# A change to a kernel

A Trainium2 kernel in raw Bass. Each change is traced through the code before it is run; then its result is given, and at the end why.

## The inputs

The reference program's inputs, by name, type and shape:

~~~text
x: float32 [6250, 256]
src: int32 [100000]
dst: int32 [100000]
L0_gnn_W_w: float32 [256, 256]
L0_gnn_W_b: float32 [256]
L0_gnn_a_w: float32 [512]
L0_gnn_a_b: float32 [1]
L0_mix_Wq: float32 [256, 256]
L0_mix_bq: float32 [256]
L0_mix_Wk: float32 [256, 256]
L0_mix_bk: float32 [256]
L0_mix_Wv: float32 [256, 256]
L0_mix_bv: float32 [256]
L0_mix_Wo: float32 [256, 256]
L0_mix_bo: float32 [256]
L0_mix_W1: float32 [256, 1024]
L0_mix_b1: float32 [1024]
L0_mix_W2: float32 [1024, 256]
L0_mix_b2: float32 [256]
L0_mix_ln1_g: float32 [256]
L0_mix_ln1_b: float32 [256]
L0_mix_ln2_g: float32 [256]
L0_mix_ln2_b: float32 [256]
L0_ffn_router_w1: float32 [256, 128]
L0_ffn_router_b1: float32 [128]
L0_ffn_router_w2: float32 [128, 6]
L0_ffn_router_b2: float32 [6]
L0_ffn_expert_w1: float32 [6, 256, 256]
L0_ffn_expert_b1: float32 [6, 256]
L0_ffn_expert_w2: float32 [6, 256, 256]
L0_ffn_expert_b2: float32 [6, 256]
L0_ffn_expert_w3: float32 [6, 256, 256]
L0_ffn_expert_b3: float32 [6, 256]
~~~

## The kernel

This version passes the check below. Parts that the changes do not touch are left out, as marked.

~~~python
import concourse.bass as bass
from concourse import mybir
from contextlib import ExitStack
F32 = mybir.dt.float32
I32 = mybir.dt.int32
U32 = mybir.dt.uint32
ALU = mybir.AluOpType
ACT = mybir.ActivationFunctionType
AX = mybir.AxisListType
N, D, E = 6250, 256, 100000
R = 125
RW = R + 1
# ... lines 13 to 23 left out
FF, RH, NX = 1024, 128, 6
# ... lines 25 to 35 left out
MR = 256
MT = (2 * N - NX) // MR + NX
REG = -(-N // MR) * MR
ROWS = NX * REG + MR
MW = D + NX + 2
RB6 = 6
# ... lines 42 to 44 left out
    it, per, j = step
# ... lines 46 to 54 left out
    for it in range(2):
# ... lines 56 to 60 left out
    for it in range(NC // 2 - 1, NC // 2 + 1):
# ... lines 62 to 64 left out
    def step(it, h, slot, now=True):
# ... lines 66 to 82 left out
def gps_kernel(nc, x, src, dst, gW, gWb, ga, gab, Wq, bq, Wk, bk, Wv, bv, Wo, bo, W1, b1, W2, b2,
# ... lines 84 to 86 left out
    moe_rows = nc.dram_tensor("moe_rows", [ROWS, MW], F32, kind="Internal").ap()
    slots = nc.dram_tensor("sorted_slots", [SLOTS, 2], I32, kind="Internal").ap()
    with ExitStack() as ctx:
        def sb(name, shape, dt=F32):
            return ctx.enter_context(nc.sbuf_tensor(name, shape, dt))
        def sem(name):
            return ctx.enter_context(nc.semaphore(name))
        bank = [ctx.enter_context(nc.psum_tensor(f"bank{i}", [128, 512], F32)) for i in range(8)]
# ... lines 95 to 115 left out
            def take(*shape):
                n = 1
                for s in shape:
                    n *= s
                a = area[:, place[0]:place[0] + n]
                place[0] += n
                assert place[0] <= AREA, place[0]
                if len(shape) == 2:
                    a = a.rearrange("p (a b) -> p a b", a=shape[0])
                if len(shape) == 3:
                    a = a.rearrange("p (a b c) -> p a b c", a=shape[0], b=shape[1])
                return a
            take.place = place
            return take
        take = carve(0)
# ... lines 131 to 171 left out
        def norm_in(dve, c, k, bias):
            mine = m_ln[k]
            dve.wait_ge(mine, at(c, 4, 1))
            nc.vector.tensor_tensor(y1[0:R, k, :, :], y1[0:R, k, :, :], bias[0:R, :].unsqueeze(1).to_broadcast([R, 2, D]), ALU.add).then_inc(mine, 1)
# ... lines 176 to 197 left out
        def root(act, c, k):
            act.wait_ge(m_va[k], at(c, 1, 1))
            wait(act, m_x1 if k == 0 else m_y, at(c))
            nc.scalar.activation(lv[0:R, k, :], mv[0:R, k, :, 1], ACT.Ln, bias=eps[0:R, :]).then_inc(m_lv[k], 1)
            act.wait_ge(m_lv[k], at(c, 1, 1))
            nc.scalar.activation(rs[0:R, k, :], lv[0:R, k, :], ACT.Exp, scale=-0.5).then_inc(m_rs[k], 1)
        def rows(t):
            return xn[:, bass.ds(t, 1), :].rearrange("p a b -> p (a b)")
# ... lines 206 to 300 left out
        with nc.Block() as block:
            @block.sync
            def _(sp):
                last = E - (L - 1) * COLS
                for arr, to in ((src, srci), (dst, dsti)):
                    for a, b in ((0, 112), (112, L - 1)):
                        sp.dma_start(to[a:b, :], arr[a * COLS:b * COLS].rearrange("(p c) -> p c", c=COLS)).then_inc(edges_in, 16)
                    sp.dma_start(to[L - 1:L, 0:last], arr[(L - 1) * COLS:E].rearrange("(p c) -> p c", p=1)).then_inc(edges_in, 16)
                for i in range(NC):
                    sp.dma_start(xn[:, 2 * i:2 * i + 2, :],
                                 x[CH * i:CH * (i + 1), :].rearrange("(t p) d -> p t d", p=R)).then_inc(x_in, 16)
                with sp.Fori(0, NC) as it:
                    for j in range(2):
                        t = (it, 2, j)
                        sp.wait_ge(p_row, at(t, 1, 1))
                        sp.dma_start(table[bass.ds(at(t, R), R), :], whs[0:R, j, :]).then_inc(p_out[j], 16)
                for j in range(2):
                    sp.wait_ge(p_out[j], 16 * NC)
                def store(c, j):
                    sp.wait_ge(m_x1, at(c, 1, 1))
                    sp.dma_start(x1_rows[bass.ds(at(c, R), R), :], x1[0:R, j, :, :].rearrange("p t d -> p (t d)")).then_inc(x1_out[j], 16)
                attention(lambda: None, lambda c, j, left: store(c, j), sp)
                for j in range(2):
                    sp.wait_ge(x1_out[j], 16 * (NC // 2 + 1 - j))
            @block.gpsimd
            def _(g):
                empty = area[:, 0:2 * SLOTS // 128].rearrange("p (s k) -> p s k", k=2)
                g.iota(empty[:, :, 0:1].bitcast(I32), pattern=[[1, SLOTS // 128], [0, 1]], base=0, channel_multiplier=SPREAD).then_inc(const_step, 1)
# ... lines 329 to 331 left out
                g.iota(iota_row[:, :], pattern=[[1, RW]], base=0, channel_multiplier=0, allow_small_or_imprecise_dtypes=True)
                g.iota(iota_blk[:, :], pattern=[[1, NT]], base=0, channel_multiplier=0, allow_small_or_imprecise_dtypes=True)
                g.iota(iota_g[:, :], pattern=[[1, NG]], base=0, channel_multiplier=0, allow_small_or_imprecise_dtypes=True)
                g.iota(iota8[:, :], pattern=[[1, 8]], base=0, channel_multiplier=0, allow_small_or_imprecise_dtypes=True)
# ... lines 336 to 338 left out
                g.affine_select(out=ident[:, :], in_=ident[:, :], compare_op=ALU.not_equal, fill=1.0, base=0,
                                pattern=[[-1, 128]], channel_multiplier=1)
                g.wait_ge(prefilled, 16)
                g.affine_select(out=tri, in_=ones[:, :], compare_op=ALU.is_gt, fill=0.0, base=0,
                                pattern=[[1, 128]], channel_multiplier=-1)
                heads = diag_mask.rearrange("p (h e) -> p h e", h=4)
                g.affine_select(out=heads, in_=ones[:, :].rearrange("p (h e) -> p h e", h=4), compare_op=ALU.is_ge,
                                fill=0.0, base=0, pattern=[[-HD, 4], [0, HD]], channel_multiplier=1).then_inc(const_step, 1)
                g.wait_ge(const_step, 5)
                g.affine_select(out=heads, in_=heads, compare_op=ALU.is_ge, fill=0.0, base=HD - 1,
# ... lines 349 to 359 left out
                def scatter(it, first):
                    for s in range(2):
# ... lines 362 to 365 left out
                        g.tensor_copy(stage_pos[:, s, :], posi[:, bass.ds(col, STAGE)])
                        g.tensor_copy(stage_pay[:, s, :, :], pay[:, bass.ds(col, STAGE), :]).then_inc(staged, 1)
                        g.wait_ge(staged, it * 2 + s + 1)
                        hold(g)
                        for c in range(STAGE):
                            g.indirect_dma_start(out=slots, out_offset=bass.IndirectOffsetOnAxis(ap=stage_pos[:, s, c:c + 1], axis=0),
# ... lines 372 to 379 left out
            def _(dve):
# ... lines 381 to 404 left out
                with dve.Fori(0, NT // FEW) as a:
# ... lines 406 to 410 left out
                    V.tensor_copy(tot[:, bass.ds(a * FEW, FEW)], few_tots).then_inc(count_step, 1)
# ... lines 412 to 428 left out
                def scan(b, j):
                    dve.wait_ge(mask_ready, at(b, 1, 1))
                    wait(dve, placed, at(b, 1, -1))
                    V.tensor_tensor_scan(cums[j % 2], onesl, masks[j % 5], off[:, bass.ds(at(b), 1)], ALU.mult, ALU.add).then_inc(scanned, 1)
# ... lines 433 to 450 left out
                with dve.Fori(0, NT) as t:
                    V.bn_stats(sts[:, bass.ds(t, 1), :].rearrange("p a b -> p (a b)"),
                               xn[:, bass.ds(t, 1), :].rearrange("p a b -> p (a b)")).then_inc(ln_step, 1)
# ... lines 454 to 465 left out
                def normalise(t, j):
                    wait(dve, p_tp, at(t, 1, -1))
                    V.tensor_scalar(xs[0:R, 0, j, :], rows(at(t)), mvs[:, bass.ds(at(t), 1), 0], rstd_all[:, bass.ds(at(t), 1)],
                                    ALU.subtract, ALU.mult).then_inc(xn_ready, 1)
                def proj(t, j):
# ... lines 471 to 485 left out
                    V.tensor_copy(fd[:, bass.ds(at(t), 1)], whs[0:R, j, D:D + 1])
                    V.tensor_copy(fr[:, bass.ds(at(t), 1)], fr_one[0:R, j:j + 1]).then_inc(p_wh, 1)
# ... lines 488 to 532 left out
                def prepare(c, j):
                    for r in range(2):
                        t = at(c, 2, r)
                        last_p = V.tensor_scalar(xs[0:R, j, r, :], rows(t), mvs[:, bass.ds(t, 1), 0], rstd_all[:, bass.ds(t, 1)],
# ... lines 537 to 554 left out
            def _(act):
                A = nc.scalar
# ... lines 557 to 561 left out
                for a, b in ((0, per // 2), (per // 2, per)):
                    act.dma_start(moe_rows.rearrange("(p r) c -> p r c", p=128)[:, a:b, :],
                                  blank.unsqueeze(1).to_broadcast([128, b - a, MW])).then_inc(blanked, 16)
                act.wait_ge(count_step, 3 * NT // FEW)
                def mask(it, h):
                    for j in range(2):
                        b = (it, SOME, h + j)
                        wait(act, mask_ready, at(b, 1, -1))
                        A.activation(dists[j % 2], blk, ACT.Abs, bias=iota_blk[:, bass.ds(at(b), 1)], scale=-1.0).then_inc(mask_dist, 1)
                    for j in range(2):
# ... lines 572 to 574 left out
                        A.activation(masks[(h + j) % 5], dists[j % 2], ACT.Relu, bias=ones[:, 0:1], scale=-1.0).then_inc(mask_ready, 1)
# ... lines 576 to 581 left out
                A.activation(rstd_all[:, :], mvs[:, :, 1], ACT.Sqrt, bias=eps[0:R, :]).then_inc(sd_ready, 1)
                A.preload_act_table_set("natural_log_exp_and_others")
                def proj(t, j):
                    act.wait_ge(p_tp, at(t, 1, 1))
                    wait(act, p_wk, at(t, 1, -1))
                    A.copy(xnT[:, j, :, 0:R], bank[j][:, 0:2 * R].rearrange("p (k n) -> p k n", k=2)).then_inc(p_tc, 1)
                def keys(t, j):
                    act.wait_ge(p_kb, at(t, 1, 1))
                    wait(act, p_kv, at(t, 1, -1))
                    A.activation(ke[0:R, j, :], kb[0:R, j, :], ACT.Exp)
                    A.activation(kr[0:R, j, :], kb[0:R, j, :], ACT.Relu).then_inc(p_ke, 1)
# ... lines 593 to 601 left out
                def attend_in(c, j):
                    act.wait_ge(m_xt, at(c, 1, 1))
                    wait(act, m_q, at(c, 1, -1))
                    A.copy(xnT[:, j, :, :], bank[XB][:, 0:2 * CH].rearrange("p (k n) -> p k n", k=2)).then_inc(m_xc, 1)
                def attend_q(c, j):
                    act.wait_ge(m_q, at(c, 1, 1))
                    wait(act, m_phi, at(c))
                    for m in range(2):
                        A.activation(qe[:, m, :], bank[QB][:, m * CH:(m + 1) * CH], ACT.Exp, bias=bias_q[:, m:m + 1])
                    for m in range(2):
                        last = A.activation(qr[:, m, :], bank[QB][:, m * CH:(m + 1) * CH], ACT.Relu, bias=bias_q[:, m:m + 1])
                    last.then_inc(m_qa, 1)
                def denominators(c):
                    act.wait_ge(m_nd, at(c, 1, 1))
                    wait(act, m_o, at(c))
                    A.activation(att, bank[DEN][:, 0:2 * CH].rearrange("p (m n) -> p m n", m=2), ACT.Identity,
                                 bias=small[:, :]).then_inc(m_den, 1)
# ... lines 619 to 719 left out
        take = carve(graph)
# ... lines 721 to 754 left out
        with nc.Block() as block:
            @block.sync
            def _(sp):
                def load(s, j):
                    if j % 2 == 0:
                        wait(sp, a_s, at(s, 1, 2 - RG))
                        sp.dma_start(payi[:, j % RG:j % RG + 2, :, :].rearrange("p g t k -> p g (t k)"),
                                     slots[bass.ds(at(s, GS), 2 * GS), :].rearrange("(g p t) k -> p g (t k)", g=2, t=GT)).then_inc(pay_in[j % RG // 2], 16)
                def load_x1(c, j):
                    wait(sp, m_ln[1], at(c, 4, -7))
                    sp.dma_start(x1[0:R, j, :, :].rearrange("p t d -> p (t d)"), x1_rows[bass.ds(at(c, R), R), :]).then_inc(x1_in[j], 16)
# ... lines 766 to 770 left out
                together(sp, [(0, load)], feed)
            @block.gpsimd
            def _(g):
                last_node = g.to_reg(N - 1)
                def gather(s, j):
# ... lines 776 to 779 left out
                    for t in range(GT):
                        g.indirect_dma_start(out=gath[:, j % RG, t, :], out_offset=None, in_=table,
                                             in_offset=bass.IndirectOffsetOnAxis(ap=payi[:, j % RG, t, 0:1], axis=0),
# ... lines 783 to 785 left out
            def _(dve):
# ... lines 787 to 790 left out
                blocks = [dve.alloc_register(f"block{i}") for i in range(4)]
                def block_of(j):
                    return dve.snap(blocks[j % 4], min_val=0, max_val=NT - 1)
# ... lines 794 to 807 left out
                def group_peak(s, j):
# ... lines 809 to 811 left out
                    dve.reg_load(blocks[j % 4], group_block[0:1, bass.ds(at(s), 1)])
# ... lines 813 to 815 left out
                    V.tensor_copy(frm[0:R, b, 0:1], fr[:, bass.ds(r, 1)])
                def row_score(s, j):
# ... lines 818 to 820 left out
                    V.tensor_tensor(gt[0:R, b:b + 1], gmax[0:R, b:b + 1], fr_c[:, bass.ds(r, 1)], ALU.add).then_inc(d_m, 1)
# ... lines 822 to 825 left out
                def new_max(s, j):
# ... lines 827 to 830 left out
                    V.tensor_tensor(frm[0:R, b, 1:2], gl[0:R, b:b + 1], mrun[0:R, bass.ds(r, 1)], ALU.max).then_inc(d_m, 1)
                def old_less_new(s, j):
# ... lines 833 to 836 left out
                    V.tensor_tensor(gd[0:R, b:b + 1], mrun[0:R, bass.ds(r, 1)], frm[0:R, b, 1:2], ALU.subtract).then_inc(d_m, 1)
                def keep_max(s, j):
# ... lines 839 to 842 left out
                    V.tensor_copy(mrun[0:R, bass.ds(r, 1)], frm[0:R, b, 1:2]).then_inc(d_frm, 1)
# ... lines 844 to 862 left out
                def gather_up(s, j):
# ... lines 864 to 868 left out
                    row = acc[:, bass.ds(r, 1), :].rearrange("p a b -> p (a b)")
# ... lines 870 to 876 left out
                def feed_norm(c, j):
                    norm_out(dve, c, 1, y1[0:R, 1, :, :], g2, be2).then_inc(m_y, 1)
                    dve.wait_ge(m_y, at(c, 1, 1))
                    both_rows = xn[:, bass.ds(at(c, 2), 2), :]
# ... lines 881 to 892 left out
            def _(act):
                A = nc.scalar
                A.preload_act_table_set("natural_log_exp_and_others")
                def spread(s, j):
# ... lines 897 to 899 left out
                    A.activation(hot[0:R, b, :], bank[XT[j % 2]][0:R, :], ACT.Sign).then_inc(a_hot, 1)
                def rescale(s, j):
# ... lines 902 to 904 left out
                    A.activation(alpha[0:R, j % 5:j % 5 + 1], gd[0:R, b:b + 1], ACT.Exp).then_inc(a_alpha, 1)
                def apart(s, j):
# ... lines 907 to 909 left out
                    for t in range(GT):
                        last = A.activation(dist[:, b, t, :], iota_row[:, :], ACT.Abs, bias=payr[:, j % RG, t, 1:2], scale=-1.0)
                    last.then_inc(a_dist, 1)
                def weigh(s, j):
# ... lines 914 to 917 left out
                    for t in range(GT):
                        last = A.activation(sm[:, b, t, :], dist[:, b, t, :], ACT.Exp, bias=e4[:, b, t:t + 1], scale=-10000.0)
                    last.then_inc(a_s, 1)
                def feed_in(c, j):
                    act.wait_ge(m_t1, at(c, 1, 1))
                    wait(act, m_h, at(c, 4))
                    A.copy(x1T, bank[TB][:, 0:2 * CH].rearrange("p (k n) -> p k n", k=2)).then_inc(m_tc1, 1)
                def hidden(c, p):
                    act.wait_ge(m_h, at(c, 4, p + 1))
                    wait(act, m_ff, at(c))
                    for i in range(2):
                        f = 2 * p + i
                        last = A.activation(hT[:, f, :], bank[HB[p % 2]][:, i * CH:(i + 1) * CH], ACT.Relu, bias=bias_1[:, f:f + 1])
# ... lines 931 to 1005 left out
        take = carve(0)
        w_x1, w_x2, w_x3 = (take(2 * NX, D) for _ in range(3))
        b_x1, b_x2 = take(2 * NX), take(2 * NX)
        b_x3 = take(NX, D)
        ej_i, base_i = take(MT).bitcast(I32), take(MT).bitcast(I32)
        kept = take.place[0]
        w_r1 = take(2, RH)
        w_r2 = take(NX)
        b_r1 = take(1)
        b_r2 = take(NX)
        tri3 = take(128)
        inv6 = take(NX)
        reg6 = take(NX)
        iota_j = take(MT)
# ... lines 1020 to 1027 left out
        lg, lm, pe_, prob, p2, eq, iw, oh1, oh2, sel, ca, cb, pp, q1, q2 = (take(ST, NX) for _ in range(15))
# ... lines 1029 to 1031 left out
        cum = take(NS + 1, NX)
        csum = take(NX)
        nt6, ti6, tf6, te6, tg6, dl6 = (take(NX) for _ in range(6))
        cmp_j, cmd_j = take(MT, NX), take(MT, NX)
        ej_f, base_f = take(MT), take(MT)
# ... lines 1037 to 1074 left out
        loadsx = [
            (w_x1, ew1.rearrange("e (k p) n -> p (e k) n", p=128)), (w_x2, ew2.rearrange("e (k p) n -> p (e k) n", p=128)),
            (w_x3, ew3.rearrange("e (k p) n -> p (e k) n", p=128)), (b_x1, eb1.rearrange("e (m p) -> p (e m)", p=128)),
            (b_x2, eb2.rearrange("e (m p) -> p (e m)", p=128)), (b_x3, eb3.partition_broadcast(128)),
        ]
        with nc.Block() as block:
            @block.sync
            def _(sp):
                for to, frm_ in loads3:
                    sp.dma_start(to, frm_, allow_slow_non_contiguous=True).then_inc(w3_in, 16)
                for to, frm_ in loadsx:
                    sp.dma_start(to, frm_, allow_slow_non_contiguous=True).then_inc(wx_in, 16)
                for g in range(NS):
                    sp.wait_ge(d_x2, NP * (g + 1))
                    sp.dma_start(out[g * ST * R:(g + 1) * ST * R, :].rearrange("(t p) d -> p t d", p=R),
                                 xn[:, g * ST:(g + 1) * ST, :]).then_inc(base_out, 16)
                sp.wait_ge(base_out, 16 * NS)
                sp.wait_ge(wx_in, 16 * len(loadsx))
            @block.gpsimd
            def _(g_):
                g_.affine_select(out=tri3, in_=ones[:, :], compare_op=ALU.is_gt, fill=0.0, base=0,
                                 pattern=[[1, 128]], channel_multiplier=-1)
                g_.iota(inv6, pattern=[[-1, NX]], base=NX, channel_multiplier=0, allow_small_or_imprecise_dtypes=True)
                g_.iota(reg6, pattern=[[REG, NX]], base=0, channel_multiplier=0, allow_small_or_imprecise_dtypes=True)
                g_.iota(iota_j, pattern=[[1, MT]], base=0, channel_multiplier=0, allow_small_or_imprecise_dtypes=True)
                g_.iota(ids, pattern=[[R, NT]], base=0, channel_multiplier=1).then_inc(c3, 1)
                last_row = g_.to_reg(ROWS - 1)
                g_.wait_ge(c3, 1)
                for g in range(NS):
# ... lines 1104 to 1111 left out
                    for i in range(ST):
                        for k in range(2):
                            g_.indirect_dma_start(out=moe_rows, out_offset=bass.IndirectOffsetOnAxis(ap=posi3[0:R, b, k, i:i + 1], axis=0),
# ... lines 1115 to 1119 left out
            def _(dve):
# ... lines 1121 to 1152 left out
                def along(a):
                    return a[0:R, :].unsqueeze(2).to_broadcast([R, ST, NX])
                def across(a):
                    return a[0:R, :].unsqueeze(1).to_broadcast([R, ST, NX])
                def route(g):
# ... lines 1158 to 1161 left out
                    step(V.tensor_tensor(lg[0:R], bank[LG[b]][0:R, 0:ST * NX].rearrange("p (t e) -> p t e", e=NX), across(b_r2), ALU.add))
# ... lines 1163 to 1192 left out
                    V.tensor_tensor(pay3[0:R, b, :, D:D + NX], ca[0:R], cb[0:R], ALU.add).then_inc(d_cw, 1)
                    dve.wait_ge(t_rank, g + 1)
                    step(V.tensor_tensor(pp[0:R], bank[PB][0:R, 0:ST * NX].rearrange("p (t e) -> p t e", e=NX), across(reg6), ALU.add))
# ... lines 1196 to 1209 left out
                step(V.tensor_scalar(ti6.bitcast(I32), bank[PB][:, 0:NX], MR / 2 - 0.5, 1.0 / MR, ALU.add, ALU.mult))
                step(V.tensor_copy(nt6, ti6.bitcast(I32)))
                step(V.tensor_scalar(tf6, nt6, float(MR), None, ALU.mult))
                step(V.tensor_tensor(tg6, bank[PB][:, 0:NX], tf6, ALU.is_gt))
                step(V.tensor_tensor(nt6, nt6, tg6, ALU.add))
                step(V.scalar_tensor_tensor(tf6, nt6, -1.0, iota8[:, 0:NX], ALU.add, ALU.bypass))
                step(V.scalar_tensor_tensor(tg6, tf6, float(MR), bank[PB][:, 0:NX], ALU.mult, ALU.is_ge))
                step(V.tensor_tensor(nt6, nt6, tg6, ALU.subtract))
                step(V.tensor_tensor_scan(te6, ones[:, 0:NX], nt6, 0.0, ALU.mult, ALU.add))
                step(V.tensor_scalar(dl6, nt6, -float(MR), float(REG), ALU.mult, ALU.add))
                step(V.tensor_tensor(cmp_j, iota_j.unsqueeze(2).to_broadcast([128, MT, NX]), te6.unsqueeze(1).to_broadcast([128, MT, NX]), ALU.is_ge))
                V.tensor_reduce(ej_f, cmp_j, AX.X, ALU.add)
                step(V.tensor_tensor(cmd_j, cmp_j, dl6.unsqueeze(1).to_broadcast([128, MT, NX]), ALU.mult))
                step(V.tensor_reduce(base_f, cmd_j, AX.X, ALU.add))
                step(V.scalar_tensor_tensor(base_f, iota_j, float(MR), base_f, ALU.mult, ALU.add))
                V.tensor_scalar(ej_i, ej_f, float(NX - 1), None, ALU.min)
                step(V.tensor_scalar(base_i, base_f, float(NX * REG), None, ALU.min))
            @block.scalar
            def _(act):
                A = nc.scalar
                A.preload_act_table_set("natural_log_exp_and_others")
                def relus(g):
                    act.wait_ge(z3, 3)
                    for i in range(ST):
                        t = g * ST + i
                        A.activation(acc[:, t, 0:D], acc[:, t, 0:D], ACT.Relu, scale=rec[0:R, t:t + 1]).then_inc(a_relu, 1)
                def root(g):
                    act.wait_ge(d_va, g + 1)
                    A.activation(lv3[0:R, :], mv3[0:R, g % 2, :, 1], ACT.Ln, bias=eps[0:R, :]).then_inc(a_lv, 1)
                    act.wait_ge(a_lv, g + 1)
                    A.activation(rs3[0:R, :], lv3[0:R, :], ACT.Exp, scale=-0.5).then_inc(a_rs, 1)
                def features(g):
# ... lines 1242 to 1244 left out
                    for i in range(ST):
                        A.activation(pay3[0:R, g % 2, i, 0:D], xn[:, g * ST + i, :], ACT.Identity, bias=nm3[0:R, i:i + 1],
                                     scale=rs3[0:R, i:i + 1]).then_inc(a_feat, 1)
                def turned(c):
# ... lines 1249 to 1251 left out
                    A.copy(featT[:, c % 2, :, :], bank[FT[c % 2]][:, 0:2 * CH].rearrange("p (k n) -> p k n", k=2)).then_inc(a_ft, 1)
                def hidden(c):
                    act.wait_ge(w3_in, 16 * len(loads3))
                    act.wait_ge(t_r, c + 1)
                    if c >= 2:
                        act.wait_ge(t_lg, c - 1)
                    A.activation(rh[:, c % 2, :], bank[RB[c % 2]][:, 0:CH], ACT.Relu, bias=b_r1).then_inc(a_rh, 1)
                relus(0)
                for g in range(NS):
                    root(g)
                    features(g)
                    for c in range(g * NP, (g + 1) * NP):
                        turned(c)
                        if c > g * NP:
                            hidden(c - 1)
                    hidden((g + 1) * NP - 1)
                    if g + 1 < NS:
                        relus(g + 1)
                    act.wait_ge(d_lm, g + 1)
                    A.activation(pe_[0:R], lm[0:R], ACT.Exp).then_inc(a_pe, 1)
                    act.wait_ge(d_dd, g + 1)
                    A.activation(ee[0:R, :], dd[0:R, :], ACT.Exp).then_inc(a_ee, 1)
            @block.tensor
            def _(pe):
                T = nc.tensor
                def turn(c):
                    pe.wait_ge(a_feat, 2 * c + 2)
                    if c >= 2:
                        pe.wait_ge(a_ft, c - 1)
                    g, i = c // NP, 2 * (c % NP)
                    for k in range(2):
                        for r in range(2):
                            last = T.transpose(bank[FT[c % 2]][:, k * CH + r * R:k * CH + (r + 1) * R],
                                               pay3[0:R, g % 2, i + r, k * 128:(k + 1) * 128], ident[0:R, 0:R])
                    last.then_inc(t_ft, 1)
                def router(c):
                    pe.wait_ge(w3_in, 16 * len(loads3))
                    pe.wait_ge(a_ft, c + 1)
                    if c >= 2:
                        pe.wait_ge(a_rh, c - 1)
                    for k in range(2):
                        last = T.matmul(bank[RB[c % 2]][:, 0:CH], w_r1[:, k, :], featT[:, c % 2, k, :], start=(k == 0), stop=(k == 1))
                    last.then_inc(t_r, 1)
                def logits(c):
                    pe.wait_ge(a_rh, c + 1)
                    g, i = c // NP, 2 * (c % NP)
                    if g >= 2:
                        pe.wait_ge(d_lm, g - 1)
                    for r in range(2):
                        last = T.matmul(bank[LG[g % 2]][0:R, (i + r) * NX:(i + r + 1) * NX], rh[:, c % 2, r * R:(r + 1) * R], w_r2,
                                        start=True, stop=True)
                    last.then_inc(t_lg, 1)
                def ranks(g):
                    pe.wait_ge(c3, 1)
                    pe.wait_ge(d_sel, g + 1)
                    if g > 0:
                        pe.wait_ge(d_cum, g)
                        pe.wait_ge(d_pos, g)
                    T.matmul(bank[PB][0:R, 0:ST * NX], tri3[0:R, 0:R], sel[0:R].rearrange("p t e -> p (t e)"), start=True, stop=False)
                    for i in range(ST - 1):
                        T.matmul(bank[PB][0:R, (i + 1) * NX:ST * NX], ones[0:R, 0:R],
                                 sel[0:R, i, :].unsqueeze(1).to_broadcast([R, ST - 1 - i, NX]), start=False, stop=False, skip_group_check=True)
                    T.matmul(bank[PB][0:R, 0:ST * NX], ones[0:R, 0:R], cum[0:R, g, :].unsqueeze(1).to_broadcast([R, ST, NX]),
                             start=False, stop=True).then_inc(t_rank, 1)
                for g in range(NS):
                    for c in range(g * NP, (g + 1) * NP):
                        turn(c)
                        if c > g * NP:
                            router(c - 1)
                        if c > g * NP + 1:
                            logits(c - 2)
                    last = (g + 1) * NP - 1
                    router(last)
                    logits(last - 1)
                    logits(last)
                    ranks(g)
                pe.wait_ge(d_cum, NS)
                pe.wait_ge(d_pos, NS)
                T.matmul(bank[PB][:, 0:NX], ones[0:R, :], cum[0:R, NS, :], start=True, stop=True).then_inc(t_cnt, 1)
        take = carve(kept)
# ... lines 1332 to 1347 stand in the diff
        a_u = sem("a_u")
        t_m = sem("t_m")
        a_m = sem("a_m")
        t_d = sem("t_d")
        d_wb = sem("d_wb")
        d_y = sem("d_y")
        added = sem("added")
# ... lines 1355 to 1368 stand in the diff
                for j in range(MT):
                    g.wait_ge(d_y, 2 * j + 2)
                    if j > 0:
                        g.wait_ge(added, 32 * j)
                    for s in range(2):
                        g.indirect_dma_start(out=out, out_offset=bass.IndirectOffsetOnAxis(ap=rowi[:, j % RB6, s, MW - 2:MW - 1], axis=0),
                                             in_=yo[:, j % 3, s, :], in_offset=None, bounds_check=last_node, oob_is_err=False,
                                             compute_op=ALU.add).then_inc(added, 16)
                g.wait_ge(added, 32 * MT)
            @block.vector
            def _(dve):
                V = nc.vector
# ... lines 1381 to 1407 stand in the diff
                        V.tensor_scalar(wb3[:, s, :], b_x3[:, bass.ds(e, 1), :].rearrange("p a b -> p (a b)"),
                                        rowt[:, j % RB6, s, bass.ds(e + D, 1)], None, ALU.mult).then_inc(d_wb, 1)
                def weighed(j):
                    e = expert(j)
                    dve.wait_ge(t_d, j + 1)
                    if j >= 3:
                        dve.wait_ge(added, 32 * (j - 2))
                    for s in range(2):
# ... lines 1416 to 1433 stand in the diff
                def turned(j):
                    act.wait_ge(t_t, j + 1)
                    if j >= 2:
# ... lines 1437 to 1456 stand in the diff
                turned(1)
                for j in range(MT):
                    if j + 1 < MT:
                        up(j + 1)
                    mid(j)
                    if j + 2 < MT:
                        turned(j + 2)
            @block.tensor
# ... lines 1465 to 1471 stand in the diff
                        for s in range(2):
                            last = T.transpose(bank[TB2][:, k * MR + s * 128:k * MR + (s + 1) * 128],
# ... lines 1474 to 1480 stand in the diff
                    for m in range(2):
                        for k in range(2):
                            last = T.matmul(bank[H1[j % 2]][:, m * MR:(m + 1) * MR], s_x1[:, j % 2, k, m * 128:(m + 1) * 128], rowT[:, j % 2, k, :],
# ... lines 1484 to 1490 stand in the diff
                    for m in range(2):
                        for k in range(2):
                            last = T.matmul(bank[H2[j % 2]][:, m * MR:(m + 1) * MR], s_x2[:, j % 2, k, m * 128:(m + 1) * 128], h1[:, j % 2, k, :],
# ... lines 1494 to 1500 stand in the diff
                    for s in range(2):
                        for k in range(2):
                            last = T.matmul(bank[YB[j % 2]][:, s * D:(s + 1) * D], h2[:, j % 2, k, s * 128:(s + 1) * 128], s_x3[:, j % 2, k, :],
                                            start=(k == 0), stop=(k == 1))
                    last.then_inc(t_d, 1)
                turn(0)
                up(0)
                turn(1)
                for j in range(MT):
                    if j + 1 < MT:
                        up(j + 1)
                    mid(j)
                    if j + 2 < MT:
                        turn(j + 2)
                    if j > 0:
                        down(j - 1)
                down(MT - 1)
_INS = ['x', 'src', 'dst', 'L0_gnn_W_w', 'L0_gnn_W_b', 'L0_gnn_a_w', 'L0_gnn_a_b', 'L0_mix_Wq', 'L0_mix_bq', 'L0_mix_Wk',
        'L0_mix_bk', 'L0_mix_Wv', 'L0_mix_bv', 'L0_mix_Wo', 'L0_mix_bo', 'L0_mix_W1', 'L0_mix_b1', 'L0_mix_W2', 'L0_mix_b2',
        'L0_mix_ln1_g', 'L0_mix_ln1_b', 'L0_mix_ln2_g', 'L0_mix_ln2_b', 'L0_ffn_router_w1', 'L0_ffn_router_b1',
        'L0_ffn_router_w2', 'L0_ffn_router_b2', 'L0_ffn_expert_w1', 'L0_ffn_expert_b1', 'L0_ffn_expert_w2',
        'L0_ffn_expert_b2', 'L0_ffn_expert_w3', 'L0_ffn_expert_b3']
_OUTS = [((N, D), 'float32')]
def kernel(**inputs):
    import numpy as _np
    import concourse.bacc as _bacc
    from concourse import mybir as _mybir
    from concourse.bass_utils import run_bass_kernel_spmd as _run
    nc = _bacc.Bacc("TRN2", target_bir_lowering=False, num_devices=1)
    arrays, args = {}, []
    for name in _INS:
        a = _np.ascontiguousarray(inputs[name])
        arrays[f"in_{name}_dram"] = a
        args.append(nc.dram_tensor(f"in_{name}_dram", a.shape, _mybir.dt.from_np(a.dtype), kind="ExternalInput").ap())
    for i, (shape, dtype) in enumerate(_OUTS):
        dt = _mybir.dt.from_np(_np.dtype(dtype))
        args.append(nc.dram_tensor(f"out_{i}_dram", shape, dt, kind="ExternalOutput").ap())
    gps_kernel(nc, *args)
    r = _run(nc, [arrays], core_ids=[0])
    return r.results[0]["out_0_dram"]
~~~

## The check

Each version is built for the chip and then run in the instruction-level simulator with its race detector on. The run must end, and the outputs must be finite and agree with the reference within bounds. A version can fail by a data race, a semaphore race, a deadlock, NaN or inf, wrong values, a read of memory that it has not written, or a refusal by the build. The simulator fills memory that was never written with NaN and refuses most reads of bytes that still belong to an earlier tile.

## Change 1, to the kernel above

~~~diff
--- before.py
+++ after.py
@@ -1332,16 +1332,17 @@
         rowt = take(RB6, 2, MW)
         rowi = rowt.rearrange("p a b c -> p (a b c)").bitcast(I32).rearrange("p (a b c) -> p a b c", a=RB6, b=2)
         s_x1, s_x2, s_x3 = (take(2, 2, D) for _ in range(3))
-        s_b1, s_b2 = take(2, 2), take(2, 2)
+        s_b = take(4, 4)
         rowT = take(2, 2, MR)
         h1, h2 = take(2, 2, MR), take(2, 2, MR)
         wb3 = take(2, D)
         yo = take(3, 2, D)
         TB2, H1, H2, YB = 0, (1, 2), (3, 4), (5, 6)
-        row_in = [sem(f"row_in{i}") for i in range(RB6)]
-        s_w1 = sem("s_w1")
-        s_w2 = sem("s_w2")
-        s_w3 = sem("s_w3")
+        row_in = [sem(f"row_in{i}") for i in range(3)]
+        s_w1 = [sem(f"s_w1_{i}") for i in range(2)]
+        s_bw = sem("s_bw")
+        s_w2 = [sem(f"s_w2_{i}") for i in range(2)]
+        s_w3 = [sem(f"s_w3_{i}") for i in range(2)]
         t_t = sem("t_t")
         a_t = sem("a_t")
         t_u = sem("t_u")
@@ -1355,14 +1356,44 @@
         with nc.Block() as block:
             @block.sync
             def _(sp):
-                regs = [sp.alloc_register(f"base{i}") for i in range(2)]
+                bases = [sp.alloc_register(f"base{i}") for i in range(2)]
+                experts = [sp.alloc_register(f"of{i}") for i in range(4)]
+                def expert(j):
+                    return sp.snap(experts[j % 4], min_val=0, max_val=NX - 1)
+                def rows_of(j):
+                    sp.reg_load(bases[j % 2], base_i[0:1, j:j + 1])
+                    b = sp.snap(bases[j % 2], min_val=0, max_val=NX * REG)
+                    if j >= RB6:
+                        sp.wait_ge(added, 32 * (j - RB6 + 1))
+                    sp.dma_start(rowt[:, j % RB6, :, :], moe_rows[bass.ds(b, MR), :].rearrange("(p s) c -> p s c", s=2)).then_inc(row_in[j % 3], 16)
+                def weights1(j):
+                    sp.reg_load(experts[j % 4], ej_i[0:1, j:j + 1])
+                    if j >= 2:
+                        sp.wait_ge(t_u, j - 1)
+                    sp.dma_start(s_x1[:, j % 2, :, :], w_x1[:, bass.ds(expert(j) * 2, 2), :]).then_inc(s_w1[j % 2], 16)
+                def weights2(j):
+                    if j >= 2:
+                        sp.wait_ge(t_m, j - 1)
+                    sp.dma_start(s_x2[:, j % 2, :, :], w_x2[:, bass.ds(expert(j) * 2, 2), :]).then_inc(s_w2[j % 2], 16)
+                def weights3(j):
+                    if j >= 2:
+                        sp.wait_ge(t_d, j - 1)
+                    sp.dma_start(s_x3[:, j % 2, :, :], w_x3[:, bass.ds(expert(j) * 2, 2), :]).then_inc(s_w3[j % 2], 16)
+                rows_of(0)
+                weights1(0)
+                rows_of(1)
+                weights1(1)
+                weights2(0)
+                for j in range(2, 4):
+                    rows_of(j)
                 for j in range(MT):
-                    sp.reg_load(regs[j % 2], base_i[0:1, j:j + 1])
-                    b = sp.snap(regs[j % 2], min_val=0, max_val=NX * REG)
-                    if j >= RB6:
-                        sp.wait_ge(t_t, j - RB6 + 1)
-                        sp.wait_ge(added, 32 * (j - RB6 + 1))
-                    sp.dma_start(rowt[:, j % RB6, :, :], moe_rows[bass.ds(b, MR), :].rearrange("(p s) c -> p s c", s=2)).then_inc(row_in[j % RB6], 16)
+                    weights3(j)
+                    if j + 1 < MT:
+                        weights2(j + 1)
+                    if j + 2 < MT:
+                        weights1(j + 2)
+                    if j + 4 < MT:
+                        rows_of(j + 4)
             @block.gpsimd
             def _(g):
                 last_node = g.to_reg(N - 1)
@@ -1381,27 +1412,16 @@
                 regs = [dve.alloc_register(f"expert{i}") for i in range(4)]
                 def expert(j):
                     return dve.snap(regs[j % 4], min_val=0, max_val=NX - 1)
-                def stage1(j):
+                def biases(j):
                     dve.reg_load(regs[j % 4], ej_i[0:1, j:j + 1])
                     e = expert(j)
-                    if j >= 2:
-                        dve.wait_ge(t_u, j - 1)
-                        dve.wait_ge(a_u, j - 1)
-                    V.tensor_copy(s_b1[:, j % 2, :], b_x1[:, bass.ds(e * 2, 2)])
-                    V.tensor_copy(s_x1[:, j % 2, :, :], w_x1[:, bass.ds(e * 2, 2), :]).then_inc(s_w1, 1)
-                def stage2(j):
+                    if j >= 4:
+                        dve.wait_ge(a_m, j - 3)
+                    V.tensor_copy(s_b[:, j % 4, 0:2], b_x1[:, bass.ds(e * 2, 2)])
+                    V.tensor_copy(s_b[:, j % 4, 2:4], b_x2[:, bass.ds(e * 2, 2)]).then_inc(s_bw, 1)
+                def weighed_bias(j):
                     e = expert(j)
-                    if j >= 2:
-                        dve.wait_ge(t_m, j - 1)
-                        dve.wait_ge(a_m, j - 1)
-                    V.tensor_copy(s_b2[:, j % 2, :], b_x2[:, bass.ds(e * 2, 2)])
-                    V.tensor_copy(s_x2[:, j % 2, :, :], w_x2[:, bass.ds(e * 2, 2), :]).then_inc(s_w2, 1)
-                def stage3(j):
-                    e = expert(j)
-                    if j >= 2:
-                        dve.wait_ge(t_d, j - 1)
-                    V.tensor_copy(s_x3[:, j % 2, :, :], w_x3[:, bass.ds(e * 2, 2), :]).then_inc(s_w3, 1)
-                    dve.wait_ge(row_in[j % RB6], 16 * (j // RB6 + 1))
+                    dve.wait_ge(row_in[j % 3], 16 * (j // 3 + 1))
                     if j > 0:
                         dve.wait_ge(d_y, 2 * j)
                     for s in range(2):
@@ -1416,18 +1436,15 @@
                         dve.wait_ge(d_wb, 2 * j + s + 1)
                         V.scalar_tensor_tensor(yo[:, j % 3, s, :], bank[YB[j % 2]][:, s * D:(s + 1) * D],
                                                rowt[:, j % RB6, s, bass.ds(e + D, 1)], wb3[:, s, :], ALU.mult, ALU.add).then_inc(d_y, 1)
-                stage1(0)
-                stage1(1)
-                stage2(0)
+                biases(0)
+                biases(1)
                 for j in range(MT + 1):
                     if j + 2 < MT:
-                        stage1(j + 2)
-                    if j + 1 < MT:
-                        stage2(j + 1)
+                        biases(j + 2)
                     if j > 0:
                         weighed(j - 1)
                     if j < MT:
-                        stage3(j)
+                        weighed_bias(j)
             @block.scalar
             def _(act):
                 A = nc.scalar
@@ -1437,20 +1454,20 @@
                         act.wait_ge(t_u, j - 1)
                     A.copy(rowT[:, j % 2, :, :], bank[TB2][:, :].rearrange("p (k n) -> p k n", k=2)).then_inc(a_t, 1)
                 def up(j):
-                    act.wait_ge(s_w1, j + 1)
+                    act.wait_ge(s_bw, j + 1)
                     act.wait_ge(t_u, j + 1)
                     if j >= 2:
                         act.wait_ge(t_m, j - 1)
                     for m in range(2):
-                        last = A.activation(h1[:, j % 2, m, :], bank[H1[j % 2]][:, m * MR:(m + 1) * MR], ACT.Relu, bias=s_b1[:, j % 2, m:m + 1])
+                        last = A.activation(h1[:, j % 2, m, :], bank[H1[j % 2]][:, m * MR:(m + 1) * MR], ACT.Relu, bias=s_b[:, j % 4, m:m + 1])
                     last.then_inc(a_u, 1)
                 def mid(j):
-                    act.wait_ge(s_w2, j + 1)
+                    act.wait_ge(s_bw, j + 1)
                     act.wait_ge(t_m, j + 1)
                     if j >= 2:
                         act.wait_ge(t_d, j - 1)
                     for m in range(2):
-                        last = A.activation(h2[:, j % 2, m, :], bank[H2[j % 2]][:, m * MR:(m + 1) * MR], ACT.Relu, bias=s_b2[:, j % 2, m:m + 1])
+                        last = A.activation(h2[:, j % 2, m, :], bank[H2[j % 2]][:, m * MR:(m + 1) * MR], ACT.Relu, bias=s_b[:, j % 4, 2 + m:3 + m])
                     last.then_inc(a_m, 1)
                 turned(0)
                 up(0)
@@ -1465,7 +1482,7 @@
             def _(pe):
                 T = nc.tensor
                 def turn(j):
-                    pe.wait_ge(row_in[j % RB6], 16 * (j // RB6 + 1))
+                    pe.wait_ge(row_in[j % 3], 16 * (j // 3 + 1))
                     if j > 0:
                         pe.wait_ge(a_t, j)
                     for k in range(2):
@@ -1474,7 +1491,7 @@
                                                rowt[:, j % RB6, s, k * 128:(k + 1) * 128], ident[:, :])
                     last.then_inc(t_t, 1)
                 def up(j):
-                    pe.wait_ge(s_w1, j + 1)
+                    pe.wait_ge(s_w1[j % 2], 16 * (j // 2 + 1))
                     pe.wait_ge(a_t, j + 1)
                     if j >= 2:
                         pe.wait_ge(a_u, j - 1)
@@ -1484,7 +1501,7 @@
                                             start=(k == 0), stop=(k == 1))
                     last.then_inc(t_u, 1)
                 def mid(j):
-                    pe.wait_ge(s_w2, j + 1)
+                    pe.wait_ge(s_w2[j % 2], 16 * (j // 2 + 1))
                     pe.wait_ge(a_u, j + 1)
                     if j >= 2:
                         pe.wait_ge(a_m, j - 1)
@@ -1494,7 +1511,7 @@
                                             start=(k == 0), stop=(k == 1))
                     last.then_inc(t_m, 1)
                 def down(j):
-                    pe.wait_ge(s_w3, j + 1)
+                    pe.wait_ge(s_w3[j % 2], 16 * (j // 2 + 1))
                     pe.wait_ge(a_m, j + 1)
                     if j >= 2:
                         pe.wait_ge(d_y, 2 * (j - 1))
~~~

### Trace

1. Hunks in order.
 - Allocation: `s_b1, s_b2` (2×2 each) become `s_b = take(4, 4)`. `row_in` shrinks from `RB6` = 6 semaphores to 3. `s_w1`, `s_w2`, `s_w3` become pairs, and `s_bw` is new.
 - Sync block: new `rows_of`, `weights1`, `weights2`, `weights3`. Weight copies into `s_x1`, `s_x2`, `s_x3` move from vector to DMA, and the wait on `t_t` goes.
 - Vector block: `stage1/2/3` become `biases` and `weighed_bias`.
 - Scalar block: `up` and `mid` wait on `s_bw` and read `s_b[:, j % 4, ...]`.
 - Tensor block: `turn` waits `row_in[j % 3]` at `16 * (j // 3 + 1)`. `up`, `mid`, `down` wait `16 * (j // 2 + 1)` on the pairs.

2. Space: `s_b` takes 16 floats where the pair took 4 + 4, so growth is 32 bytes per partition. The limit `AREA` is not printed and the growth is tiny. Each slot j % 4 holds two `b_x1` columns (0:2) and two `b_x2` columns (2:4), matching the reads at `m:m + 1` and `2 + m:3 + m`.

3. Can `biases(j)` overwrite a slot still being read? For j = 4 it waits `a_m` >= 1. That count comes from the scalar engine's `mid(0)`, which stands after `up(0)` in that strict FIFO queue. Both readers of slot 0 are finished. `s_bw` is incremented by the second copy of the pair, and the vector queue is in order, so `s_bw` >= j + 1 covers both copies. The line `dve.wait_ge(a_m, j - 3)` answers this.

4. Registers. Vector `regs` has four: at trip j, `biases(j + 2)` loads (j + 2) % 4 while `weighed(j - 1)` and `weighed_bias(j)` use (j - 1) % 4 and j % 4, all different. On sync, `experts[j % 4]` is loaded in `weights1(j)`, used in `weights2(j)` and `weights3(j)`, and reloaded only by `weights1(j + 4)` in trip j + 2, after `weights3(j)` in trip j. No stale index.

5. Weight slots: does `weights1(2)` disturb `s_x1` slot 0? It waits `t_u` >= 1, so `up(0)` has read the slot, and that `up(0)` had already passed `s_w1[0]` >= 16. The next increments on `s_w1[0]` therefore begin after the earlier wait was met. `up(2)` wants 32, which needs both DMAs. The same holds for `s_w2` through `t_m` and `s_w3` through `t_d`: at most one DMA is outstanding per semaphore. The sources `w_x1..w_x3` were loaded in the earlier block, whose sync stream ends with `sp.wait_ge(wx_in, 16 * len(loadsx))`. The copies are SBUF to SBUF, partitions in dim 0, contiguous rows, which DMA can do.

6. Row buffers: with `t_t` removed, can a `rowt` slot be overwritten early? `rows_of(6)` waits `added` >= 32, so the scatter of trip 0 has completed. That scatter waited `d_y` >= 2, after `weighed(0)`, after `t_d` >= 1, and `down(0)` comes after `turn(0)` on the tensor queue. Every reader of slot 0 is behind that chain.

7. Now `row_in`, with its six slots over three semaphores. Which DMAs increment `row_in[0]`? Rows 0, 3, 6 and so on, each by 16. The prologue runs `rows_of(0)`, `weights1(0)`, `rows_of(1)`, `weights1(1)`, `weights2(0)`, then `rows_of(2)` and `rows_of(3)`. Their waits are guarded by `if j >= RB6` and `if j >= 2`; none is active for these indices. Hence the DMAs of rows 0 and 3 can both be in flight with nothing between them except issue order.

8. `turn(0)` waits `pe.wait_ge(row_in[0], 16)`. Does issue order on one queue make the first 16 belong to row 0? The Trainium skill's DMA page says a DMA's 16 counts come from up to 16 engines finishing independently, and that completion is not FIFO per issuing engine. It describes this case: two DMAs in flight on one semaphore let the later one's early counts fill the earlier threshold. For example, row 0 may stand at 12 with row 3 contributing 4, giving 16 while four engines' shares of row 0 have not landed. The vector wait in `weighed_bias(0)` has the same threshold and the same defect.

9. Other pairs. `rows_of(4)` runs in trip 0 after `weights1(2)`, whose `t_u` >= 1 proves only `turn(0)` and `up(0)`. Row 1, also on `row_in[1]`, may be unfinished. `rows_of(5)` in trip 1 follows `t_m` >= 1 and `t_u` >= 2, which prove `mid(0)` and `up(1)`; `turn(2)` stands after `mid(0)` on the tensor queue, so row 2 may be outstanding too.

10. Middle trip, j = 2: `rows_of(6)` waits `added` >= 32, hence `down(0)`, which follows `turn(3)` in tensor trip 1. Row 3's wait has been met by then. So from row 6 on, the `added` wait separates the sharers; the defect is confined to pairs 0/3, 1/4 and 2/5. The old code had six semaphores, and each reuse followed an `added` wait.

11. Deadlock: in trip j, `rows_of(j + 4)` needs `added` >= 32(j - 1), thus `down(j - 2)`. That needs `weights3(j - 2)`, `weights2(j - 1)`, `weights1(j)` and row j + 1, all issued in trips before j. Vector `weighed(j - 1)` needs `down(j - 1)`, which needs `s_bw` up to j + 1, already supplied by `biases(j)`. In the last trips the `< MT` guards omit loads that no consumer asks for. No cycle appears.

12. Weighing: the first fault met is `turn(0)`'s wait on `row_in[0]` at 16, which increments from rows 0 and 3 can both meet. The unordered pair is present on every build since no wait separates the two DMAs. A consequent early read of `rowt` slot 0 depends on timing and ranks below. The doubt is only whether the detector takes same-queue DMAs as ordered, which the DMA page does not support. The forecast is a semaphore race.

Verdict before the run: it fails with a semaphore race (chance of passing: 10 in 100).

### Result

The version failed with a semaphore race.

~~~text
SemaphoreRace: SP (I-11582) increments semaphore 234:row_in0 from 16 to 32 and is not ordered after DVE (I-20858)'s wait for it >= 16, which can be met by SP (I-11521) (incremented it to 16) and also by this update: on hardware the wait may pass after either.
~~~

## Trying a fix

Steps 7 to 9 found it: `row_in0` going 16 to 32 (I-11582) is row 3, I-11521 is row 0, and DVE I-20858 is `weighed_bias(0)`. Each `rows_of(j)` must follow row j - 3's landing; a `t_t` wait supplies that for all pairs without new semaphores.

~~~diff
--- before.py
+++ after.py
@@ -1364,4 +1364,6 @@
                     sp.reg_load(bases[j % 2], base_i[0:1, j:j + 1])
                     b = sp.snap(bases[j % 2], min_val=0, max_val=NX * REG)
+                    if j >= 3:
+                        sp.wait_ge(t_t, j - 2)
                     if j >= RB6:
                         sp.wait_ge(added, 32 * (j - RB6 + 1))
~~~

`t_t` >= j - 2 proves `turn(j - 3)` passed its `row_in` wait, so row j's increments follow the 16 that both the PE and DVE waits counted. The risk is deadlock: in trip j, `rows_of(j + 4)` needs `turn(j + 1)`, whose row and weights were issued in earlier trips, and row 3 needs only `turn(0)`. No semaphore or space is added. A hidden second fault is the remaining doubt. Chance of passing: 88 in 100.

The patched version passed the check.

The pass confirms that the `t_t` wait is enough for the tensor and vector waits alike, and the check found no second fault; the patched version was not run on a chip. It cures the fault: rows 3, 4 and 5 are now loaded after rows 0, 1 and 2 have landed. The three semaphores and the places of the loads in the sync stream stay. It gives up the overlap within the pairs 0/3, 1/4 and 2/5, with the sync loads behind each held `rows_of` held too. From row 6 the `added` wait already implied this order.

## Why change 1 failed

The deciding rule is that an increment which a `>=` wait did not count is safe if it is ordered after that wait, or after the increments which the wait counted; row 3's was ordered after neither. The Trainium skill's DMA page gives the hardware reason: the engines of one DMA finish independently, so a later DMA's early counts can fill an earlier threshold. A chip could therefore read stale `rowt`; the failing version was not run on one.

The repair uses the second half of the rule. `turn(0)` waits for row 0's full count, and its finish raises `t_t`, so row 3 starts after the counted increments. Vector's wait need not have passed, and it can stay on `row_in`.

Before the change, six semaphores kept the prefetched rows apart, and the `t_t` and `added` waits stood before each reuse.

The trace in hindsight. The forecast of a semaphore race was right; steps 7 and 8 decided it, and step 9 found the other two pairs.

Step 10 holds: `added` >= 32 lies behind `down(0)`, which follows `turn(3)`, so row 6's increment comes after the counted increments of rows 0 and 3. That is enough for the vector wait too, although `weighed_bias(3)` may not yet have passed it.

Step 12 is wrong in "the first fault met is `turn(0)`'s wait": the message names a DVE wait, which step 8 had also listed. The result settles the doubt over same-queue DMAs: the detector does not take their completion increments as ordered by the queue. The early read of `rowt` that step 12 ranked second is ruled out in the patched version by the order it adds.

To carry over. When DMA buffers are made to share fewer completion semaphores, check for each sharer that the next DMA on that semaphore is issued either after every engine's wait on the earlier count, or after the earlier DMA's full count has arrived; one engine's wait on that full count, passed on to the issuing engine, then serves the other engines' `>=` waits as well.
